# Splitting the last round of the pairwise-product pipeline into two half-width steps and moving one more field's products to the Pool engine

A Trainium2 kernel in raw Bass, reviewed for correctness before it was run.

## The reference

~~~python
import numpy as np
import jax
import jax.numpy as jnp
def _softmax(x, axis=-1):
    return jax.nn.softmax(x, axis=axis)
def _gelu(x):
    return jax.nn.gelu(x, approximate=True)
def _silu(x):
    return jax.nn.silu(x)
def _sigmoid(x):
    return jax.nn.sigmoid(x)
def _layernorm(x, axis=-1, eps=1e-05):
    m = jnp.mean(x, axis=axis, keepdims=True)
    v = jnp.var(x, axis=axis, keepdims=True)
    return (x - m) / jnp.sqrt(v + eps)
def _scatter_add(tgt, idx, src, axis=0):
    return tgt.at[idx].add(src)
def _segment_sum(src, seg, n):
    return jax.ops.segment_sum(src, seg, n)
kernel_name = 'mk_rec_standalone_d1_rec_r8_b08e5a'
def setup_inputs(seed: int=0):
    np.random.seed(seed)
    _w = jnp.asarray
    def _rec_inputs():
        import jax
        import jax.numpy as jnp
        _rk = jax.random.key(seed)
        r_dense_inputs = -0.00338568 + 1.0005 * jax.random.normal(jax.random.fold_in(_rk, 1), (2048, 13), jnp.float32)
        r_sparse_inputs = jnp.stack([jax.random.randint(jax.random.fold_in(jax.random.fold_in(_rk, 2), 0), (2048,), 2, 12500, jnp.int32), jax.random.randint(jax.random.fold_in(jax.random.fold_in(_rk, 2), 1), (2048,), 1, 99999, jnp.int32), jax.random.randint(jax.random.fold_in(jax.random.fold_in(_rk, 2), 2), (2048,), 0, 12500, jnp.int32), jax.random.randint(jax.random.fold_in(jax.random.fold_in(_rk, 2), 3), (2048,), 5, 12500, jnp.int32), jax.random.randint(jax.random.fold_in(jax.random.fold_in(_rk, 2), 4), (2048,), 20, 99993, jnp.int32), jax.random.randint(jax.random.fold_in(jax.random.fold_in(_rk, 2), 5), (2048,), 0, 99993, jnp.int32), jax.random.randint(jax.random.fold_in(jax.random.fold_in(_rk, 2), 6), (2048,), 2, 99999, jnp.int32), jax.random.randint(jax.random.fold_in(jax.random.fold_in(_rk, 2), 7), (2048,), 2, 99995, jnp.int32), jax.random.randint(jax.random.fold_in(jax.random.fold_in(_rk, 2), 8), (2048,), 0, 99999, jnp.int32), jax.random.randint(jax.random.fold_in(jax.random.fold_in(_rk, 2), 9), (2048,), 2, 99986, jnp.int32), jax.random.randint(jax.random.fold_in(jax.random.fold_in(_rk, 2), 10), (2048,), 4, 99999, jnp.int32), jax.random.randint(jax.random.fold_in(jax.random.fold_in(_rk, 2), 11), (2048,), 15, 99999, jnp.int32), jax.random.randint(jax.random.fold_in(jax.random.fold_in(_rk, 2), 12), (2048,), 0, 99989, jnp.int32), jax.random.randint(jax.random.fold_in(jax.random.fold_in(_rk, 2), 13), (2048,), 5, 99990, jnp.int32), jax.random.randint(jax.random.fold_in(jax.random.fold_in(_rk, 2), 14), (2048,), 2, 99996, jnp.int32), jax.random.randint(jax.random.fold_in(jax.random.fold_in(_rk, 2), 15), (2048,), 3, 99994, jnp.int32), jax.random.randint(jax.random.fold_in(jax.random.fold_in(_rk, 2), 16), (2048,), 0, 99998, jnp.int32), jax.random.randint(jax.random.fold_in(jax.random.fold_in(_rk, 2), 17), (2048,), 13, 99998, jnp.int32), jax.random.randint(jax.random.fold_in(jax.random.fold_in(_rk, 2), 18), (2048,), 10, 12498, jnp.int32), jax.random.randint(jax.random.fold_in(jax.random.fold_in(_rk, 2), 19), (2048,), 0, 99999, jnp.int32), jax.random.randint(jax.random.fold_in(jax.random.fold_in(_rk, 2), 20), (2048,), 0, 99995, jnp.int32), jax.random.randint(jax.random.fold_in(jax.random.fold_in(_rk, 2), 21), (2048,), 1, 99998, jnp.int32), jax.random.randint(jax.random.fold_in(jax.random.fold_in(_rk, 2), 22), (2048,), 1, 99997, jnp.int32), jax.random.randint(jax.random.fold_in(jax.random.fold_in(_rk, 2), 23), (2048,), 2, 99989, jnp.int32), jax.random.randint(jax.random.fold_in(jax.random.fold_in(_rk, 2), 24), (2048,), 6, 12500, jnp.int32), jax.random.randint(jax.random.fold_in(jax.random.fold_in(_rk, 2), 25), (2048,), 2, 99995, jnp.int32)], axis=1)
        return (r_dense_inputs, r_sparse_inputs)
    r_dense_inputs, r_sparse_inputs = _rec_inputs()
    def _L0_rec_setup():
        import jax, jax.numpy as jnp
        import numpy as np
        FIELD_NUM = 26
        N_DENSE = 13
        EMBED_DIM = 32
        VOCAB = 12500
        HIDDEN = [256, 128, 64]
        BATCH = 2048
        key = jax.random.key(seed)
        ks = jax.random.split(key, 10)
        u = lambda k, shape, s=0.05: jax.random.uniform(k, shape, jnp.float32, -s, s)
        dense_inputs = jax.random.normal(ks[0], (BATCH, N_DENSE), jnp.float32)
        sparse_inputs = jax.random.randint(ks[1], (BATCH, FIELD_NUM), 0, VOCAB, jnp.int64)
        tables = u(ks[2], (FIELD_NUM, VOCAB, EMBED_DIM))
        w_z = u(ks[3], (FIELD_NUM, EMBED_DIM, HIDDEN[0]))
        w_p = u(ks[4], (FIELD_NUM, FIELD_NUM, HIDDEN[0]))
        l_b = u(ks[5], (HIDDEN[0],))
        W1 = u(ks[6], (HIDDEN[0] + N_DENSE, HIDDEN[1]))
        b1 = jnp.zeros((HIDDEN[1],), jnp.float32)
        Wf = u(ks[7], (HIDDEN[1], 1))
        bf = jnp.zeros((1,), jnp.float32)
        return dict(dense_inputs=dense_inputs, sparse_inputs=sparse_inputs, tables=tables, w_z=w_z, w_p=w_p, l_b=l_b, W1=W1, b1=b1, Wf=Wf, bf=bf)
    _L0_rec_all = _L0_rec_setup()
    _L0_rec_in = {k: v for k, v in _L0_rec_all.items() if k in ('tables', 'w_z', 'w_p', 'l_b', 'W1', 'b1', 'Wf', 'bf')}
    del _L0_rec_all
    return {'r_dense_inputs': r_dense_inputs, 'r_sparse_inputs': r_sparse_inputs, 'L0_rec_tables': _L0_rec_in['tables'], 'L0_rec_w_z': _L0_rec_in['w_z'], 'L0_rec_w_p': _L0_rec_in['w_p'], 'L0_rec_l_b': _L0_rec_in['l_b'], 'L0_rec_W1': _L0_rec_in['W1'], 'L0_rec_b1': _L0_rec_in['b1'], 'L0_rec_Wf': _L0_rec_in['Wf'], 'L0_rec_bf': _L0_rec_in['bf']}
def reference(r_dense_inputs, r_sparse_inputs, L0_rec_tables, L0_rec_w_z, L0_rec_w_p, L0_rec_l_b, L0_rec_W1, L0_rec_b1, L0_rec_Wf, L0_rec_bf):
    import jax
    import jax.numpy as jnp
    def _L0_rec_ref(dense_inputs, sparse_inputs, tables, w_z, w_p, l_b, W1, b1, Wf, bf):
        import jax, jax.numpy as jnp
        import numpy as np
        FIELD_NUM = 26
        N_DENSE = 13
        EMBED_DIM = 32
        VOCAB = 12500
        HIDDEN = [256, 128, 64]
        BATCH = 2048
        embed = tables[jnp.arange(FIELD_NUM)[None, :], sparse_inputs]
        z = embed
        p = jnp.einsum('bfe,bge->bfg', embed, embed)
        l_z = jnp.einsum('bfe,feh->bh', z, w_z)
        l_p = jnp.einsum('bfg,fgh->bh', p, w_p)
        l_1 = jax.nn.relu(jnp.concatenate([l_z + l_p + l_b, dense_inputs], axis=-1))
        h = jax.nn.relu(l_1 @ W1 + b1)
        return jax.nn.sigmoid(h @ Wf + bf)
    y = _L0_rec_ref(r_dense_inputs, r_sparse_inputs, L0_rec_tables, L0_rec_w_z, L0_rec_w_p, L0_rec_l_b, L0_rec_W1, L0_rec_b1, L0_rec_Wf, L0_rec_bf)
    return y
_drawn_inputs = setup_inputs
def setup_inputs(seed=0):
    import zlib
    import numpy as np
    out = dict(_drawn_inputs(seed))
    spreads = {'L0_rec_b1': (0.0, 0.668)}
    factors = {'r_dense_inputs': 7.863,
     'L0_rec_tables': 8.0,
     'L0_rec_w_z': 8.0,
     'L0_rec_w_p': 8.0,
     'L0_rec_l_b': 8.0,
     'L0_rec_W1': 6.393,
     'L0_rec_Wf': 7.371}
    for name, (base, spread) in spreads.items():
        noise = np.random.default_rng([zlib.crc32(name.encode()), seed]).standard_normal(out[name].shape)
        drawn = base * np.exp(spread * noise) if base else spread * noise
        out[name] = jnp.asarray(drawn.astype(out[name].dtype))
    for name, factor in factors.items():
        out[name] = (out[name] * factor).astype(out[name].dtype)
    return out
~~~

## The kernel before

This version passed the check below.

~~~python
from contextlib import ExitStack
import concourse.bass as bass
from concourse import mybir
F32 = mybir.dt.float32
I32 = mybir.dt.int32
U32 = mybir.dt.uint32
ALU = mybir.AluOpType
ACT = mybir.ActivationFunctionType
AX = mybir.AxisListType
P = 128
Q = 32
BANK = 512
DMA = 16
WHOLE = ([(0, 4), (4, 8), (8, 12), (12, 14), (14, 16)] + [(f, f + 1) for f in range(16, 26)],
         [(0, 4), (4, 8), (8, 10), (10, 12), (12, 13), (13, 14)] + [(f, f + 1) for f in range(14, 26)])
FINE = [(0, 4), (4, 6), (6, 8), (8, 10), (10, 12)] + [(f, f + 1) for f in range(12, 26)]
STEPS = [(g, 0, 4) + WHOLE for g in range(3)]
STEPS += [(3, 0, 4, FINE, FINE)]
PAIRS = 351
def pnn_kernel(nc, dense, sparse, tables, w_z, w_low, w_high, l_b, W1, b1, Wf, bf, out):
    BATCH, NF = sparse.shape
    ND = dense.shape[1]
    _, VOCAB, E = tables.shape
    NP, H = w_low.shape
    H1 = W1.shape[1]
    TILES = BATCH // P
    PER = P // E
    CH = (NF + PER - 1) // PER
    LAST = NF - PER * (CH - 1)
    HALVES = H // P
    QUADS = P // Q
    K = BANK // P
    ROUNDS = TILES // K
    FIRST_TILES = K
    LAST_STEP = len(STEPS) - 1
    UNITS_TO = [sum(len(step[3]) for step in STEPS[:i]) for i in range(len(STEPS) + 1)]
    STAGES_TO = [sum(len(step[4]) for step in STEPS[:i]) for i in range(len(STEPS) + 1)]
    MOVED = CH - 1
    BLOCKS = 3
    PLACES = 3
    BLOCK = PLACES * Q
    LATE = LAST * E
    EARLY = NP - (P - LATE)
    TAIL = BLOCKS
    PAIR_MOVES = [(0, 2), (2, 3), (TAIL, TAIL + 1)]
    NPM = len(PAIR_MOVES)
    COPIES = 3
    POOL_STAGE = len(STEPS[LAST_STEP][4]) - 2
    POOL_TILES = (STEPS[LAST_STEP][2] - STEPS[LAST_STEP][1]) // 2
    PART = BANK // 2
    PRODS = 4
    def pairs_before(g):
        return g * (g + 1) // 2
    def stage_pairs(i, s):
        first, end = STEPS[i][4][s]
        return pairs_before(end) - pairs_before(first)
    def chunk_fields(j):
        return LAST if j == CH - 1 else PER
    def chunk_rows(j):
        return E * chunk_fields(j)
    def unit_of(i, f):
        return next(u for u, (first, end) in enumerate(STEPS[i][3]) if first <= f < end)
    def pair_move_of(c):
        return next(m for m, (first, end) in enumerate(PAIR_MOVES) if first <= c < end)
    def block_rows(c):
        return min(EARLY - BLOCK * c, BLOCK) if c < TAIL else P
    def is_first(i):
        return i == 0 or STEPS[i - 1][0] < STEPS[i][0]
    def is_last(i):
        return i == LAST_STEP or STEPS[i + 1][0] > STEPS[i][0]
    def last_step(g):
        return next(i for i in range(len(STEPS)) if STEPS[i][0] == g and is_last(i))
    def stage_of(i, f):
        return next(s for s, (first, end) in enumerate(STEPS[i][4]) if first <= f < end)
    NPAIRS = pairs_before(NF)
    MOST = max((k1 - k0) * stage_pairs(i, s) for i, (g, k0, k1, units, stages) in enumerate(STEPS) for s in range(len(stages)))
    assert E == Q and PER == QUADS and BATCH % (P * K) == 0 and ND <= Q and H1 == P
    assert NPAIRS == NP == PAIRS and BLOCK * (BLOCKS - 1) < EARLY <= BLOCK * BLOCKS and LATE == 2 * Q
    assert all(units[-1][1] == stages[-1][1] == NF for g, k0, k1, units, stages in STEPS)
    table_rows = tables.rearrange("f v e -> (f v) e")
    with ExitStack() as ctx:
        def sb(name, shape, dt=F32):
            return ctx.enter_context(nc.sbuf_tensor(name, shape, dt))
        def ps(name, shape):
            return ctx.enter_context(nc.psum_tensor(name, shape, F32))
        def sem(name):
            return ctx.enter_context(nc.semaphore(name))
        raw = sb("raw", [P, TILES, NF], I32)
        wrap = sb("wrap", [P, TILES, NF])
        bounded = sb("bounded", [P, TILES, NF])
        field_start = sb("field_start", [P, NF], I32)
        which = sb("which", [P, TILES, NF], U32)
        ident = sb("ident", [P, P])
        dense_in = sb("dense_in", [P, TILES, Q])
        dense_T = sb("dense_T", [ND, ROUNDS, QUADS, K, Q])
        wz = sb("wz", [P, MOVED, H])
        w_pair = sb("w_pair", [P, TAIL + 1, H])
        w_back = sb("w_back", [P, TAIL + 1, H])
        w1 = sb("w1", [P, HALVES, H1])
        w1_dense = sb("w1_dense", [ND, H1])
        wf = sb("wf", [H1, 1])
        lb_col = sb("lb_col", [P, HALVES])
        b1_col = sb("b1_col", [H1, 1])
        bf_one = sb("bf_one", [1, 1])
        rows = sb("rows", [P, 2, K, NF, E])
        field_rows = sb("field_rows", [P, MOVED, QUADS, K, Q])
        prod = sb("prod", [P, PRODS, MOST * E])
        pairs = sb("pairs", [P, K, NP])
        pairs_T = sb("pairs_T", [P, TAIL + 1, K, PLACES, Q])
        pair_rows = sb("pair_rows", [P, TAIL + 1, QUADS, K, Q])
        hidden0 = sb("hidden0", [P, HALVES, BANK])
        hidden1 = sb("hidden1", [H1, BANK])
        scores = sb("scores", [1, BATCH])
        ps_copy = ps("ps_copy", [P, COPIES, BANK])
        ps_h0 = ps("ps_h0", [P, HALVES, BANK])
        ps_h1 = ps("ps_h1", [P, BANK])
        ps_end = ps("ps_end", [P, BANK])
        ps_turn = ps("ps_turn", [P, K, P])
        raw_in = sem("raw_in")
        rest_in = sem("rest_in")
        dense_loaded = sem("dense_loaded")
        wz_in = sem("wz_in")
        w_pair_in = sem("w_pair_in")
        mlp_in = sem("mlp_in")
        start_made = sem("start_made")
        ident_zero = sem("ident_zero")
        ident_made = sem("ident_made")
        wrap_made = sem("wrap_made")
        bounded_made = sem("bounded_made")
        which_made = sem("which_made")
        dense_zeroed = sem("dense_zeroed")
        w_pair_made = sem("w_pair_made")
        dense_turned = sem("dense_turned")
        dense_made = sem("dense_made")
        landed = [[sem(f"landed_{i}_{u}") for u in range(len(step[3]))] for i, step in enumerate(STEPS)]
        copied = sem("copied")
        multiplied = sem("multiplied")
        summed = sem("summed")
        pool_multiplied = sem("pool_multiplied")
        pool_added = sem("pool_added")
        pool_summed = sem("pool_summed")
        rows_turned = sem("rows_turned")
        rows_laid = sem("rows_laid")
        pairs_turned = sem("pairs_turned")
        pairs_laid = sem("pairs_laid")
        tail_turned = sem("tail_turned")
        lz_summed = sem("lz_summed")
        lp_summed = sem("lp_summed")
        hidden0_made = sem("hidden0_made")
        half_summed = sem("half_summed")
        half_made = sem("half_made")
        part_made = sem("part_made")
        h1_summed = sem("h1_summed")
        hidden1_made = sem("hidden1_made")
        logit_made = sem("logit_made")
        scored = sem("scored")
        stored = sem("stored")
        MLP_LOADS = 6
        PAIR_END = [BLOCK * PAIR_MOVES[0][1], BLOCK * PAIR_MOVES[1][1], NP]
        FIELD_END = [next(g for g in range(NF) if pairs_before(g + 1) >= end) for end in PAIR_END]
        def copies(i, u):
            g, k0, k1, units, stages = STEPS[i]
            first, end = units[u]
            return ps_copy[:, (UNITS_TO[i] + u) % COPIES, 0:(end - first) * (k1 - k0) * E]\
                .rearrange("p (f k e) -> p f k e", k=k1 - k0, e=E)
        def products(i, s):
            g, k0, k1, units, stages = STEPS[i]
            return prod[:, (STAGES_TO[i] + s) % PRODS, 0:(k1 - k0) * stage_pairs(i, s) * E]\
                .rearrange("p (k n e) -> p k n e", k=k1 - k0, e=E)
        def has_landed(engine, i, u):
            g, k0, k1, units, stages = STEPS[i]
            engine.wait_ge(landed[i][u], DMA * (k1 - k0) * (units[u][1] - units[u][0]))
        block = ctx.enter_context(nc.Block())
        @block.sync
        def _(sp):
            indices = sparse.rearrange("(p t) f -> p t f", t=TILES)
            sp.dma_start(raw[:, 0:FIRST_TILES, :], indices[:, 0:FIRST_TILES, :]).then_inc(raw_in, DMA)
            sp.dma_start(raw[:, FIRST_TILES:, :], indices[:, FIRST_TILES:, :]).then_inc(rest_in, DMA)
            sp.wait_ge(dense_zeroed, 1)
            sp.dma_start(dense_in[:, :, 0:ND], dense.rearrange("(p t) d -> p t d", t=TILES)).then_inc(dense_loaded, DMA)
            wz_rows = w_z.rearrange("f e h -> (f e) h")
            sp.dma_start(wz[:, :, :], wz_rows[0:MOVED * P, :].rearrange("(j p) h -> p j h", p=P)).then_inc(wz_in, DMA)
            sp.dma_start(w_pair[0:LATE, TAIL, :], wz_rows[MOVED * P:, :]).then_inc(wz_in, DMA)
            for w, w_dram in ((w_pair, w_low), (w_back, w_high)):
                sp.dma_start(w[0:BLOCK, 0:BLOCKS, :], w_dram[0:BLOCK * BLOCKS, :].rearrange("(c p) h -> p c h", p=BLOCK))\
                    .then_inc(w_pair_in, DMA)
                sp.dma_start(w[LATE:P, TAIL, :], w_dram[EARLY:NP, :]).then_inc(w_pair_in, DMA)
            sp.dma_start(w1[:, :, :], W1[0:H, :].rearrange("(c p) n -> p c n", p=P)).then_inc(mlp_in, DMA)
            sp.dma_start(w1_dense[:, :], W1[H:H + ND, :]).then_inc(mlp_in, DMA)
            sp.dma_start(wf[:, :], Wf[:, :]).then_inc(mlp_in, DMA)
            with nc.allow_non_contiguous_dma(reason="bias columns, a few hundred values"):
                sp.dma_start(lb_col[:, :], l_b.rearrange("(c p) -> p c", p=P)).then_inc(mlp_in, DMA)
                sp.dma_start(b1_col[:, :], b1.rearrange("(p o) -> p o", o=1)).then_inc(mlp_in, DMA)
            sp.dma_start(bf_one[:, :], bf.rearrange("(p o) -> p o", o=1)).then_inc(mlp_in, DMA)
            sp.wait_ge(scored, ROUNDS + 1)
            sp.dma_start(out.rearrange("b o -> o b"), scores[:, :]).then_inc(stored, DMA)
            sp.wait_ge(stored, DMA)
        @block.gpsimd
        def _(pool):
            nc.gpsimd.iota(field_start[:, :], pattern=[[VOCAB, NF]], base=0, channel_multiplier=0)\
                .then_inc(start_made, 1)
            nc.gpsimd.memset(ident[:, :], 0.0).then_inc(ident_zero, 1)
            pool.wait_ge(ident_zero, 1)
            nc.gpsimd.affine_select(out=ident[:, :], in_=ident[:, :], compare_op=ALU.not_equal, fill=1.0, base=0,
                                    pattern=[[-1, P]], channel_multiplier=1).then_inc(ident_made, 1)
            for i, (g, k0, k1, units, stages) in enumerate(STEPS):
                if i == 0:
                    pool.wait_ge(which_made, 1)
                if i == 1:
                    pool.wait_ge(which_made, 2)
                if g >= 2 and is_first(i):
                    pool.wait_ge(multiplied, STAGES_TO[last_step(g - 2) + 1])
                    pool.wait_ge(rows_turned, CH * (last_step(g - 2) + 1))
                for f in range(NF):
                    for k in range(k0, k1):
                        t = K * g + k
                        nc.gpsimd.indirect_dma_start(
                            rows[:, g % 2, k, f, :], None, table_rows,
                            bass.IndirectOffsetOnAxis(ap=which[:, t, f:f + 1], axis=0),
                        ).then_inc(landed[i][unit_of(i, f)], DMA)
            i = LAST_STEP
            group, k0, k1, units, stages = STEPS[i]
            for s in range(POOL_STAGE, len(stages)):
                low = 0 if s < len(stages) - 1 else k1 - k0 - POOL_TILES
                first, end = stages[s]
                has_landed(pool, i, unit_of(i, end - 1))
                pool.wait_ge(summed, STAGES_TO[i] + s - PRODS + 1)
                for g in range(first, end):
                    at = pairs_before(g) - pairs_before(first)
                    own = rows[:, group % 2, k0 + low:k1, g, :].rearrange("p k (o e) -> p k o e", o=1)
                    ins = nc.gpsimd.tensor_tensor(products(i, s)[:, low:, at:at + g + 1, :],
                                                  own.broadcast_to([P, k1 - k0 - low, g + 1, E]),
                                                  rows[:, group % 2, k0 + low:k1, 0:g + 1, :], ALU.mult)
                ins.then_inc(pool_multiplied, 1)
            low = k1 - k0 - POOL_TILES
            part = products(i, len(stages) - 1)[:, low:, :, :]
            for added, wide in enumerate((E // 2, E // 4, E // 8, E // 16)):
                if added:
                    pool.wait_ge(pool_added, added)
                else:
                    pool.wait_ge(pool_multiplied, len(stages) - POOL_STAGE)
                nc.gpsimd.tensor_tensor(part[:, :, :, 0:wide], part[:, :, :, 0:wide], part[:, :, :, wide:2 * wide],
                                        ALU.add).then_inc(pool_added, 1)
            pool.wait_ge(pool_added, 4)
            nc.gpsimd.tensor_tensor(pairs[:, k0 + low:k1, pairs_before(NF - 1):].rearrange("p k (n o) -> p k n o", o=1),
                                    part[:, :, :, 0:1], part[:, :, :, 1:2], ALU.add).then_inc(pool_summed, 1)
        @block.vector
        def _(dve):
            def indices(n, first, end):
                part = (slice(None), slice(first, end), slice(None))
                nc.vector.tensor_scalar(wrap[part], raw[part], 0.0, float(VOCAB), ALU.is_lt, ALU.mult)\
                    .then_inc(wrap_made, 1)
                dve.wait_ge(wrap_made, n)
                nc.vector.scalar_tensor_tensor(out=bounded[part], in0=raw[part], scalar=float(VOCAB - 1),
                                               in1=wrap[part], op0=ALU.min, op1=ALU.add).then_inc(bounded_made, 1)
                dve.wait_ge(bounded_made, n)
                starts = field_start[:, :].rearrange("p (o f) -> p o f", o=1).broadcast_to([P, end - first, NF])
                nc.vector.scalar_tensor_tensor(out=which[part], in0=bounded[part], scalar=0.0, in1=starts,
                                               op0=ALU.max, op1=ALU.add).then_inc(which_made, 1)
            def multiply(i, s):
                group, k0, k1, units, stages = STEPS[i]
                n = STAGES_TO[i] + s
                first, end = stages[s]
                shared = i == LAST_STEP and s == len(stages) - 1
                dve.wait_ge(copied, UNITS_TO[i] + unit_of(i, end - 1) + 1 - (len(stages) - 1 - POOL_STAGE if shared else 0))
                if n >= PRODS:
                    dve.wait_ge(summed, n - PRODS + 1)
                k1 -= POOL_TILES if shared else 0
                for g in range(first, end):
                    u = unit_of(i, g)
                    own = copies(i, u)[:, g - units[u][0], 0:k1 - k0, :].rearrange("p k (o e) -> p k o e", o=1)
                    at = pairs_before(g) - pairs_before(first)
                    ins = nc.vector.tensor_tensor(products(i, s)[:, 0:k1 - k0, at:at + g + 1, :],
                                                  own.broadcast_to([P, k1 - k0, g + 1, E]),
                                                  rows[:, group % 2, k0:k1, 0:g + 1, :], ALU.mult)
                ins.then_inc(multiplied, 1)
            def add_up(i, s):
                group, k0, k1, units, stages = STEPS[i]
                n = STAGES_TO[i] + s
                first, end = (pairs_before(g) for g in stages[s])
                tiles = k1 - k0
                if i == LAST_STEP and s == len(stages) - 1:
                    dve.wait_ge(multiplied, STAGES_TO[i] + POOL_STAGE + 1)
                    tiles -= POOL_TILES
                elif i == LAST_STEP and s >= POOL_STAGE:
                    dve.wait_ge(pool_multiplied, s - POOL_STAGE + 1)
                else:
                    dve.wait_ge(multiplied, n + 1)
                if group and is_first(i) and s == 0:
                    dve.wait_ge(pairs_turned, NPM * i)
                    dve.wait_ge(tail_turned, i)
                nc.vector.tensor_reduce(pairs[:, k0:k0 + tiles, first:end], products(i, s)[:, 0:tiles, :, :], AX.X, ALU.add)\
                    .then_inc(summed, 1)
            def turn_pairs(i, m):
                group, k0, k1, units, stages = STEPS[i]
                first, end = PAIR_MOVES[m]
                dve.wait_ge(summed, STAGES_TO[i] + stage_of(i, FIELD_END[m]) + 1)
                if i == LAST_STEP and m == NPM - 1:
                    dve.wait_ge(pool_summed, 1)
                if group and is_first(i):
                    dve.wait_ge(pairs_laid, NPM * (group - 1) + m + 1)
                if first < TAIL:
                    nc.vector.transpose(pairs_T[:, first:end, k0:k1, :, :].rearrange("p c k u b -> p k c (u b)"),
                                        pairs[:, k0:k1, BLOCK * first:BLOCK * end].rearrange("p k (c x) -> p k c x", x=BLOCK))\
                        .then_inc(pairs_turned, 1)
                else:
                    nc.vector.transpose(pairs_T[:, TAIL, k0:k1, 0:LAST, :].rearrange("p k u b -> p k (u b)"),
                                        pairs[:, k0:k1, EARLY:NP]).then_inc(pairs_turned, 1)
            def lay_tail(i):
                group, k0, k1, units, stages = STEPS[i]
                if group and is_first(i):
                    dve.wait_ge(lp_summed, (TAIL + 1) * group)
                for u in range(LAST):
                    for q in range(QUADS // 2):
                        ins = nc.vector.transpose(pair_rows[LATE + Q * u:LATE + Q * (u + 1), TAIL, q, k0:k1, :],
                                                  pairs[Q * q:Q * (q + 1), k0:k1, EARLY + Q * u:EARLY + Q * (u + 1)])
                ins.then_inc(tail_turned, 1)
            def make_hidden0_half(r):
                dve.wait_ge(half_summed, HALVES)
                nc.vector.tensor_scalar(hidden0[:, 1, :], ps_h0[:, 1, :], lb_col[:, 1:2], 0.0, ALU.add, ALU.max)\
                    .then_inc(half_made, 1)
            def make_hidden1_part():
                dve.wait_ge(h1_summed, ROUNDS + 1)
                dve.wait_ge(logit_made, ROUNDS - 1)
                nc.vector.tensor_scalar(hidden1[:, PART:], ps_end[:, 0:PART], b1_col[:, 0:1], 0.0, ALU.add, ALU.max)\
                    .then_inc(part_made, 1)
            dve.wait_ge(raw_in, DMA)
            dve.wait_ge(start_made, 1)
            indices(1, 0, FIRST_TILES)
            nc.vector.memset(dense_in[:, :, :], 0.0).then_inc(dense_zeroed, 1)
            dve.wait_ge(rest_in, DMA)
            indices(2, FIRST_TILES, TILES)
            dve.wait_ge(dense_turned, 1)
            for u in range(K):
                ins = nc.vector.tensor_scalar(dense_T[:, :, :, u, :],
                                              ps_end[Q * u:Q * u + ND, :].rearrange("d (r q b) -> d r q b", q=QUADS, b=Q),
                                              0.0, None, ALU.max)
            ins.then_inc(dense_made, 1)
            dve.wait_ge(w_pair_in, 4 * DMA)
            nc.vector.tensor_tensor(w_pair[0:BLOCK, 0:BLOCKS, :], w_pair[0:BLOCK, 0:BLOCKS, :],
                                    w_back[0:BLOCK, 0:BLOCKS, :], ALU.add)
            nc.vector.tensor_tensor(w_pair[LATE:P, TAIL, :], w_pair[LATE:P, TAIL, :], w_back[LATE:P, TAIL, :], ALU.add)\
                .then_inc(w_pair_made, 1)
            for i, (g, k0, k1, units, stages) in enumerate(STEPS):
                for s in range(len(stages) + 1):
                    if s < len(stages) and (i < LAST_STEP or s < POOL_STAGE or s == len(stages) - 1):
                        multiply(i, s)
                    if s:
                        add_up(i, s - 1)
                        for m in range(NPM):
                            if stage_of(i, FIELD_END[m]) == s - 1:
                                turn_pairs(i, m)
                lay_tail(i)
            make_hidden0_half(ROUNDS - 1)
            make_hidden1_part()
        @block.scalar
        def _(act):
            def copy_fields(i, u):
                g, k0, k1, units, stages = STEPS[i]
                first, end = units[u]
                n = UNITS_TO[i] + u - COPIES
                if n >= 0:
                    before = next(b for b in range(len(STEPS)) if n < UNITS_TO[b + 1])
                    last = STEPS[before][3][n - UNITS_TO[before]][1] - 1
                    act.wait_ge(multiplied, STAGES_TO[before] + stage_of(before, last) + 1)
                has_landed(act, i, u)
                nc.scalar.copy(copies(i, u), rows[:, g % 2, k0:k1, first:end, :].rearrange("p k f e -> p f k e")).then_inc(copied, 1)
            def lay_rows(i, j):
                g, k0, k1, units, stages = STEPS[i]
                n = chunk_rows(j)
                act.wait_ge(rows_turned, CH * i + j + 1)
                if g and is_first(i):
                    if j < MOVED:
                        act.wait_ge(lz_summed, MOVED * (g - 1) + j + 1)
                    else:
                        act.wait_ge(lp_summed, (TAIL + 1) * g)
                places = field_rows[0:n, j, :, k0:k1, :] if j < MOVED else pair_rows[0:n, TAIL, :, k0:k1, :]
                nc.scalar.copy(places, ps_turn[0:n, k0:k1, :].rearrange("p k (q b) -> p q k b", b=Q)).then_inc(rows_laid, 1)
            def lay_pairs(r, m, u):
                first, end = PAIR_MOVES[m]
                if u == 0:
                    act.wait_ge(pairs_turned, NPM * last_step(r) + m + 1)
                    if r:
                        act.wait_ge(lp_summed, (TAIL + 1) * (r - 1) + end)
                for q in range(QUADS):
                    ins = nc.scalar.copy(pair_rows[Q * u:Q * (u + 1), first:end, q, :, :],
                                         pairs_T[Q * q:Q * (q + 1), first:end, :, u, :])
                if u == PLACES - 1:
                    ins.then_inc(pairs_laid, 1)
            def lay_last_pairs(i):
                g, k0, k1, units, stages = STEPS[i]
                act.wait_ge(pairs_turned, NPM * (i + 1))
                if g and is_first(i):
                    act.wait_ge(lp_summed, (TAIL + 1) * g)
                for u in range(LAST):
                    for q in range(QUADS // 2, QUADS):
                        ins = nc.scalar.copy(pair_rows[LATE + Q * u:LATE + Q * (u + 1), TAIL, q, k0:k1, :],
                                             pairs_T[Q * q:Q * (q + 1), TAIL, k0:k1, u, :])
                ins.then_inc(pairs_laid, 1)
            def make_hidden0(r):
                if r == 0:
                    act.wait_ge(mlp_in, DMA * MLP_LOADS)
                else:
                    act.wait_ge(h1_summed, r)
                if r < ROUNDS - 1:
                    act.wait_ge(lp_summed, (TAIL + 1) * (r + 1))
                else:
                    act.wait_ge(half_summed, 1)
                for h in range(HALVES if r < ROUNDS - 1 else 1):
                    nc.scalar.activation(hidden0[:, h, :], ps_h0[:, h, :], ACT.Relu, bias=lb_col[:, h:h + 1])\
                        .then_inc(hidden0_made, 1)
            def make_hidden1(r):
                act.wait_ge(h1_summed, r + 1)
                if r:
                    act.wait_ge(logit_made, r)
                columns = slice(0, PART if r == ROUNDS - 1 else BANK)
                nc.scalar.activation(hidden1[:, columns], ps_h1[:, columns], ACT.Relu, bias=b1_col[:, 0:1])\
                    .then_inc(hidden1_made, 1)
            def make_scores(r):
                act.wait_ge(logit_made, r + 1)
                places = scores[:, :].rearrange("o (q b t) -> o q t b", q=QUADS, t=TILES)[:, :, K * r:K * (r + 1), :]
                nc.scalar.activation(places, ps_end[0:1, :].rearrange("o (q t b) -> o q t b", q=QUADS, b=Q), ACT.Sigmoid,
                                     bias=bf_one[:, 0:1]).then_inc(scored, 1)
            def make_scores_part(p):
                act.wait_ge(logit_made, ROUNDS + p)
                half = QUADS // 2
                places = scores[:, :].rearrange("o (q b t) -> o q t b", q=QUADS, t=TILES)\
                    [:, half * p:half * (p + 1), K * (ROUNDS - 1):, :]
                nc.scalar.activation(places, ps_copy[0:1, p, 0:PART].rearrange("o (q t b) -> o q t b", q=half, b=Q), ACT.Sigmoid,
                                     bias=bf_one[:, 0:1]).then_inc(scored, 1)
            for i, (g, k0, k1, units, stages) in enumerate(STEPS):
                laid = 0
                for u, (first, end) in enumerate(units):
                    if i < LAST_STEP or first < stages[POOL_STAGE][0] or end == NF:
                        copy_fields(i, u)
                    if i and u == 0:
                        lay_last_pairs(i - 1)
                    if g and is_first(i):
                        if u == 0:
                            make_hidden0(g - 1)
                        if u == 1:
                            make_hidden1(g - 1)
                        if u == 2:
                            make_scores(g - 1)
                    while PER * laid + chunk_fields(laid) <= first:
                        lay_rows(i, laid)
                        laid += 1
                    if is_last(i) and 22 <= first < 25:
                        lay_pairs(g, 0, first - 22)
                for j in range(laid, CH):
                    lay_rows(i, j)
                if is_last(i):
                    for u in range(PLACES):
                        lay_pairs(g, 1, u)
            lay_last_pairs(LAST_STEP)
            make_hidden0(ROUNDS - 1)
            make_hidden1(ROUNDS - 1)
            for p in range(HALVES):
                make_scores_part(p)
        @block.tensor
        def _(pe):
            pe.wait_ge(ident_made, 1)
            pe.wait_ge(dense_loaded, DMA)
            for g in range(TILES // QUADS):
                ins = nc.tensor.transpose(ps_end[:, g * P:(g + 1) * P],
                                          dense_in[:, QUADS * g:QUADS * (g + 1), :].rearrange("p t d -> p (t d)"),
                                          ident[:, :])
            ins.then_inc(dense_turned, 1)
            pe.wait_ge(dense_made, 1)
            def turn_rows(i, j):
                g, k0, k1, units, stages = STEPS[i]
                n = chunk_fields(j)
                for u in range(unit_of(i, PER * j), unit_of(i, PER * j + n - 1) + 1):
                    has_landed(pe, i, u)
                if i or j:
                    pe.wait_ge(rows_laid, CH * i + j)
                for k in range(k0, k1):
                    ins = nc.tensor.transpose(ps_turn[0:E * n, k, :],
                                              rows[:, g % 2, k, PER * j:PER * j + n, :].rearrange("p f e -> p (f e)"),
                                              ident[:, :])
                ins.then_inc(rows_turned, 1)
            def sum_lz(r, j):
                if r == 0 and j == 0:
                    pe.wait_ge(wz_in, DMA * 2)
                if r and j == 0:
                    pe.wait_ge(hidden0_made, HALVES * r)
                pe.wait_ge(rows_laid, CH * last_step(r) + j + 1)
                for h in range(HALVES):
                    ins = nc.tensor.matmul(ps_h0[:, h, :], wz[:, j, h * P:(h + 1) * P],
                                           field_rows[:, j, :, :, :].rearrange("p q t b -> p (q t b)"),
                                           start=(j == 0), stop=False)
                ins.then_inc(lz_summed, 1)
            def sum_lp(r, c):
                if r == 0 and c == 0:
                    pe.wait_ge(w_pair_made, 1)
                pe.wait_ge(pairs_laid, NPM * r + pair_move_of(c) + 1)
                if c == TAIL:
                    pe.wait_ge(rows_laid, CH * (last_step(r) + 1))
                    pe.wait_ge(tail_turned, last_step(r) + 1)
                n = block_rows(c)
                for h in range(HALVES):
                    ins = nc.tensor.matmul(ps_h0[:, h, :], w_pair[0:n, c, h * P:(h + 1) * P],
                                           pair_rows[0:n, c, :, :, :].rearrange("p q t b -> p (q t b)"),
                                           start=False, stop=(c == TAIL))
                    if r == ROUNDS - 1 and c == TAIL:
                        ins.then_inc(half_summed, 1)
                if r < ROUNDS - 1 or c < TAIL:
                    ins.then_inc(lp_summed, 1)
            def sum_dense(r):
                if r == 0:
                    pe.wait_ge(mlp_in, DMA * MLP_LOADS)
                else:
                    pe.wait_ge(hidden1_made, r)
                columns = dense_T[:, r, :, :, :].rearrange("d q t b -> d (q t b)")
                if r < ROUNDS - 1:
                    nc.tensor.matmul(ps_h1[:, :], w1_dense[:, :], columns, start=True, stop=False)
                else:
                    pe.wait_ge(scored, r)
                    nc.tensor.matmul(ps_h1[:, 0:PART], w1_dense[:, :], columns[:, 0:PART], start=True, stop=False)
                    nc.tensor.matmul(ps_end[:, 0:PART], w1_dense[:, :], columns[:, PART:], start=True, stop=False)
            def sum_h1(r):
                for h in range(HALVES):
                    pe.wait_ge(hidden0_made, HALVES * r + h + 1)
                    ins = nc.tensor.matmul(ps_h1[:, :], w1[:, h, :], hidden0[:, h, :], start=False, stop=(h == HALVES - 1))
                ins.then_inc(h1_summed, 1)
            def sum_h1_parts():
                for h in range(HALVES):
                    if h:
                        pe.wait_ge(half_made, 1)
                    else:
                        pe.wait_ge(hidden0_made, HALVES * (ROUNDS - 1) + 1)
                    for p in range(HALVES):
                        bank = ps_end if p else ps_h1
                        ins = nc.tensor.matmul(bank[:, 0:PART], w1[:, h, :], hidden0[:, h, PART * p:PART * (p + 1)],
                                               start=False, stop=(h == HALVES - 1))
                        if h == HALVES - 1:
                            ins.then_inc(h1_summed, 1)
            def sum_logit_part(p):
                if p:
                    pe.wait_ge(part_made, 1)
                else:
                    pe.wait_ge(hidden1_made, ROUNDS)
                    pe.wait_ge(multiplied, STAGES_TO[LAST_STEP + 1] - 1)
                nc.tensor.matmul(ps_copy[0:1, p, 0:PART], wf[:, :], hidden1[:, PART * p:PART * (p + 1)], start=True, stop=True)\
                    .then_inc(logit_made, 1)
            def sum_logit(r):
                pe.wait_ge(hidden1_made, r + 1)
                if r:
                    pe.wait_ge(scored, r)
                nc.tensor.matmul(ps_end[0:1, :], wf[:, :], hidden1[:, :], start=True, stop=True).then_inc(logit_made, 1)
            for i, (r, k0, k1, units, stages) in enumerate(STEPS):
                if not is_last(i):
                    for j in range(CH):
                        turn_rows(i, j)
                    continue
                for j in range(MOVED):
                    turn_rows(i, j)
                    if j:
                        sum_lz(r, j - 1)
                    if j == 2:
                        sum_dense(r)
                for c in range(*PAIR_MOVES[0]):
                    sum_lp(r, c)
                turn_rows(i, MOVED)
                sum_lz(r, MOVED - 1)
                for c in range(*PAIR_MOVES[1]):
                    sum_lp(r, c)
                sum_lp(r, TAIL)
                if r < ROUNDS - 1:
                    sum_h1(r)
                    sum_logit(r)
            sum_h1_parts()
            for p in range(HALVES):
                sum_logit_part(p)
_INS = ['r_dense_inputs', 'r_sparse_inputs', 'L0_rec_tables', 'L0_rec_w_z', 'w_low', 'w_high', 'L0_rec_l_b',
        'L0_rec_W1', 'L0_rec_b1', 'L0_rec_Wf', 'L0_rec_bf']
def kernel(**inputs):
    import numpy as _np
    import concourse.bacc as _bacc
    from concourse import mybir as _mybir
    from concourse.bass_utils import run_bass_kernel_spmd as _run
    w_p = _np.asarray(inputs['L0_rec_w_p'])
    places = [(f, g) for g in range(w_p.shape[0]) for f in range(g + 1)]
    w_low = _np.zeros((PAIRS, w_p.shape[2]), w_p.dtype)
    w_high = _np.zeros_like(w_low)
    for i, (f, g) in enumerate(places):
        w_low[i] = w_p[f, g]
        if f < g:
            w_high[i] = w_p[g, f]
    laid = dict(inputs, w_low=w_low, w_high=w_high)
    nc = _bacc.Bacc("TRN2", target_bir_lowering=False, num_devices=1)
    arrays, args = {}, []
    for name in _INS:
        a = _np.ascontiguousarray(laid[name])
        arrays[f"in_{name}"] = a
        args.append(nc.dram_tensor(f"in_{name}", a.shape, _mybir.dt.from_np(a.dtype), kind="ExternalInput").ap())
    batch = inputs['r_dense_inputs'].shape[0]
    args.append(nc.dram_tensor("out_0", (batch, 1), _mybir.dt.float32, kind="ExternalOutput").ap())
    pnn_kernel(nc, *args)
    r = _run(nc, [arrays], core_ids=[0])
    return r.results[0]["out_0"]
~~~

## The change

The last group of four batch tiles is processed in two steps instead of one: tiles 2 and 3 first in coarse field units (`LEAD`), then tiles 0 and 1 in the fine units. The work left after the final gather is then half as wide, which should shorten the tail of the kernel. Pool now multiplies the last three stages of the final step, sharing the very last one with Vector, and `early_tail_laid` reports the first half-step's tail copy so that the round-based `pairs_laid` counts stay unchanged.

~~~diff
--- before.py
+++ after.py
@@ -14,9 +14,10 @@
 WHOLE = ([(0, 4), (4, 8), (8, 12), (12, 14), (14, 16)] + [(f, f + 1) for f in range(16, 26)],
          [(0, 4), (4, 8), (8, 10), (10, 12), (12, 13), (13, 14)] + [(f, f + 1) for f in range(14, 26)])
 FINE = [(0, 4), (4, 6), (6, 8), (8, 10), (10, 12)] + [(f, f + 1) for f in range(12, 26)]
 STEPS = [(g, 0, 4) + WHOLE for g in range(3)]
-STEPS += [(3, 0, 4, FINE, FINE)]
+LEAD = [(0, 4), (4, 8)] + [(f, f + 2) for f in range(8, 26, 2)]
+STEPS += [(3, 2, 4, LEAD, LEAD), (3, 0, 2, FINE, FINE)]
 PAIRS = 351
 def pnn_kernel(nc, dense, sparse, tables, w_z, w_low, w_high, l_b, W1, b1, Wf, bf, out):
     BATCH, NF = sparse.shape
     ND = dense.shape[1]
@@ -44,9 +45,9 @@
     TAIL = BLOCKS
     PAIR_MOVES = [(0, 2), (2, 3), (TAIL, TAIL + 1)]
     NPM = len(PAIR_MOVES)
     COPIES = 3
-    POOL_STAGE = len(STEPS[LAST_STEP][4]) - 2
+    POOL_STAGE = len(STEPS[LAST_STEP][4]) - 3
     POOL_TILES = (STEPS[LAST_STEP][2] - STEPS[LAST_STEP][1]) // 2
     PART = BANK // 2
     PRODS = 4
     def pairs_before(g):
@@ -143,8 +144,9 @@
         rows_laid = sem("rows_laid")
         pairs_turned = sem("pairs_turned")
         pairs_laid = sem("pairs_laid")
         tail_turned = sem("tail_turned")
+        early_tail_laid = sem("early_tail_laid")
         lz_summed = sem("lz_summed")
         lp_summed = sem("lp_summed")
         hidden0_made = sem("hidden0_made")
         half_summed = sem("half_summed")
@@ -395,9 +397,9 @@
                 for u in range(LAST):
                     for q in range(QUADS // 2, QUADS):
                         ins = nc.scalar.copy(pair_rows[LATE + Q * u:LATE + Q * (u + 1), TAIL, q, k0:k1, :],
                                              pairs_T[Q * q:Q * (q + 1), TAIL, k0:k1, u, :])
-                ins.then_inc(pairs_laid, 1)
+                ins.then_inc(pairs_laid if is_last(i) else early_tail_laid, 1)
             def make_hidden0(r):
                 if r == 0:
                     act.wait_ge(mlp_in, DMA * MLP_LOADS)
                 else:
@@ -496,8 +498,10 @@
                 pe.wait_ge(pairs_laid, NPM * r + pair_move_of(c) + 1)
                 if c == TAIL:
                     pe.wait_ge(rows_laid, CH * (last_step(r) + 1))
                     pe.wait_ge(tail_turned, last_step(r) + 1)
+                    if r == ROUNDS - 1:
+                        pe.wait_ge(early_tail_laid, 1)
                 n = block_rows(c)
                 for h in range(HALVES):
                     ins = nc.tensor.matmul(ps_h0[:, h, :], w_pair[0:n, c, h * P:(h + 1) * P],
                                            pair_rows[0:n, c, :, :, :].rearrange("p q t b -> p (q t b)"),
@@ -539,9 +543,9 @@
                 if p:
                     pe.wait_ge(part_made, 1)
                 else:
                     pe.wait_ge(hidden1_made, ROUNDS)
-                    pe.wait_ge(multiplied, STAGES_TO[LAST_STEP + 1] - 1)
+                    pe.wait_ge(multiplied, STAGES_TO[LAST_STEP] + POOL_STAGE + 1)
                 nc.tensor.matmul(ps_copy[0:1, p, 0:PART], wf[:, :], hidden1[:, PART * p:PART * (p + 1)], start=True, stop=True)\
                     .then_inc(logit_made, 1)
             def sum_logit(r):
                 pe.wait_ge(hidden1_made, r + 1)
~~~

## The check

The check is the build for the chip, then a run in the instruction-level simulator with its race detector on. The run must end, and the outputs must be finite and agree with the reference within bounds. The ways it can end:

A. it passes
B. a data race: two accesses to the same memory (SBUF, PSUM or DRAM) that nothing orders, a PSUM bank conflict among them
C. a semaphore race: a wait that different increments can meet, or an increment or clear that is not ordered with a wait and can change what the wait sees
D. deadlock or hang: instructions wait on each other for ever, whether the build finds the cycle, the simulator stops, or the run times out
E. NaN or inf turns up in an output or on the way
F. wrong values: finite, but they differ from the reference by more than the check allows
G. a read of memory that was never written or still holds another tile's data, or an access out of bounds
H. the build refuses the kernel: no space, an operand or instruction that the hardware rules do not allow, or a check of the builder such as low-precision accumulation
I. the chip stops the program with an error

## The review, before the run

The step tables become `UNITS_TO` = 0,15,30,45,56,75 and `STAGES_TO` = 0,18,36,54,65,84. `LAST_STEP` is 4, `POOL_STAGE` is 16 (field 23), `POOL_TILES` is 1, `CH` is 7. Step 3 is first but not last of group 3; step 4 is last but not first.

**`multiplied` and `copied` in step 4.** Scalar skips units 16 and 17, so `copied` ends at 56+16+1 = 73. Vector's shared stage waits for 56+18+1-2 = 73. Vector multiplies stages 0..15 and 18, so `multiplied` ends at 65+17 = 82. Both `add_up` of stage 18 and `sum_logit_part` wait for exactly 82.

**`ps_copy` banks.** Unit 18 has index 74, bank 2. Its previous user is index 71 (field 22), and the wait is `multiplied` >= 81, which Vector reaches after stage 15. Step 4 unit 0 replaces index 53 (fields 20-21 of step 3) and waits for 63. The final logits use banks 0 and 1 after 82. Safe.

**`prod` slots.** Pool stages 16, 17, 18 are n = 81, 82, 83 and wait for `summed` >= 78, 79, 80, exactly their previous users' sums. In stage 18 Vector writes tile 0 and Pool tile 1. `MOST` stays 104; `LEAD`'s widest stage is 51*2 = 102.

**Pool counts.** `pool_multiplied` reaches 3, matching `len(stages) - POOL_STAGE`. Vector waits for 1 and 2 at stages 16 and 17. `turn_pairs(4, 1)` ends at field 23, now Pool's stage; it follows `add_up` 16 and waits for `summed` >= 82. The tail turn waits for `pool_summed`.

**`pairs` and `pairs_T`.** Step 3 waits for `pairs_turned` 9, `tail_turned` 3 and `pairs_laid` 7..9, then writes tiles 2:4. Step 4 has no such waits, but Vector has already passed them and writes tiles 0:2. Pool's write to tile 1 follows `summed` 80, hence also those waits.

**`field_rows` and `pair_rows`.** Step 3 waits for `lz_summed` >= 13..18 and `lp_summed` >= 12. Step 4 is later on the same engines and writes the other tiles. `sum_lz(3, j)` waits for `rows_laid` >= 28+j+1, covering both steps.

**`pairs_laid`.** Group 3 gives 10, 11, 12, because `lay_last_pairs(3)` increments `early_tail_laid` instead. `sum_lp` waits for those values, and for `early_tail_laid` 1 on the tail. `tail_turned` reaches 5 = `last_step(3) + 1`. Without the new semaphore, the count would have been one ahead.

**`ps_turn`.** `turn_rows(4, 0)` waits for `rows_laid` >= 28, the end of step 3.

**Deadlock.** Scalar at step 4 unit 0 copies before `lay_last_pairs(3)` waits for `pairs_turned` 12. Vector reaches 12 from step 3 copies already made. `lay_tail(3)` needs `lp_summed` 12, whose inputs come from step 3 unit 0. The hidden-layer calls are guarded by `is_first`, so they do not repeat. `lay_pairs(3, 0, u)` still runs at firsts 22, 23, 24, since the loop visits skipped units. No cycle found.

**Gathers.** Step 3 waits for `multiplied` 36 and `rows_turned` 14, freeing all of buffer 1; step 4 inherits that. `has_landed` scales with `k1 - k0`.

**Least trusted place.** Pool stage 16 reads fields 0..23, but waits only for field 23's landing plus `summed` 78, which proves fields up to 20. Fields 21 and 22 rest on gather order in one queue. Vector's stage 18 likewise reads field 24 on the strength of field 25's landing. The passing version had the same shape: Pool read 22 and 23 behind 24's landing, and Vector read 24 behind 25's. The Trainium skill's DMA page does not promise general completion order, but the check accepted this pattern, and the new gap is no wider.

**Resources and shapes.** About 114 semaphores, 8 PSUM banks and unchanged SBUF. In the two half steps copies take at most 256 columns. Size-one tile dimensions slice and broadcast consistently. All four tiles of `field_rows` and `pair_rows` are written before use. Numerics: only the reduction tree for one tile's field 25 is Pool's, as before in kind.

A 0.90, B 0.04, C 0.01, D 0.02, E 0.003, F 0.012, G 0.005, H 0.008, I 0.002.
Forecast: A.

## The result

The version passed the check. It also gave the right result on a Trainium2 chip.

## An earlier try

An earlier version of this change deadlocked:

~~~text
DeadlockException: Deadlock detected!
simulate(): machine quiescent with 15 timeline(s) still parked — deadlock:
  core 0 I-2386: parked on SemWait { wait: SyncWait { sync_type: semaphore, id: 211, ant_name: Some("logit_made"), wait_mode: sem_ge_imm, wait_value: Some(4), wait_reg: None }, receive_overhead_ns: 8 }
  core 0 I-2388: parked on DeviceAcquire { device: Engine { engine: Activation, component: WAIT_STAGE }, role: OTHER, parts: DeviceParts { mask: 65535, mode: 0 } }
  core 0 I-2791: parked on DeviceAcquire { device: Engine { engine: PE, component: WAIT_STAGE }, role: OTHER, parts: DeviceParts { mask: 65535, mode: 0 } }
  core 0 I-2791: parked on SemWait { wait: SyncWait { sync_type: semaphore, id: 192, ant_name: Some("multiplied"), wait_mode: sem_ge_imm, wait_value: Some(83), wait_reg: None }, receive_overhead_ns: 29 }
  core 0 I-2793: parked on DeviceAcquire { device: Engine { engine: PE, component: WAIT_STAGE }, role: OTHER, parts: DeviceParts { mask: 65535, mode: 0 } }
  core 0 I-2797: parked on DeviceAcquire { device: Engine { engine: Activation, component: WAIT_STAGE }, role: OTHER, parts: DeviceParts { mask: 65535, mode: 0 } }
[cut]
~~~

From that version to this one:

~~~diff
--- before.py
+++ after.py
@@ -544,7 +544,7 @@
                     pe.wait_ge(part_made, 1)
                 else:
                     pe.wait_ge(hidden1_made, ROUNDS)
-                    pe.wait_ge(multiplied, STAGES_TO[LAST_STEP + 1] - 1)
+                    pe.wait_ge(multiplied, STAGES_TO[LAST_STEP] + POOL_STAGE + 1)
                 nc.tensor.matmul(ps_copy[0:1, p, 0:PART], wf[:, :], hidden1[:, PART * p:PART * (p + 1)], start=True, stop=True)\
                     .then_inc(logit_made, 1)
             def sum_logit(r):
~~~

## Which parts matter

Each of these was run through the same check:

- the change without its part at lines 399 to 399 (from `ins.then_inc(pairs_laid, 1)`) of the kernel before: failed with a data race ("RaceCondition: Single-core race (core 0) / WRITE(pair_rows) without proper synchronization with prior op READ(pair_rows) which is PE instruction #200, but this WRITE is only synchronized with PE instructions through #192. / Prior Instruction I-2762 :  PE Matmult out=[dt.float32@ps_h0_set+512:[[1024, 128], [1, 512]]] in=[dt.float32@pair_rows_set:[[2048, 96], [1, 512]], dt.float32@w_pair_set+128:[[1024, 96], [1, 128]]] start_tensor_calc=False stop_tensor_calc=False tile_size=(128, 128) tile_position=(0, 0)  update:S[lp_summed]++1")
- the change without its part at lines 543 to 543 (from `pe.wait_ge(multiplied, STAGES_TO[LAST_STEP + 1] - 1)`) of the kernel before: deadlocked ("DeadlockException: Deadlock detected! / simulate(): machine quiescent with 15 timeline(s) still parked — deadlock: /   core 0 I-2386: parked on SemWait { wait: SyncWait { sync_type: semaphore, id: 211, ant_name: Some("logit_made"), wait_mode: sem_ge_imm, wait_value: Some(4), wait_reg: None }, receive_overhead_ns: 8 }")

## Why

The change adds one step, gives Pool one more stage, and routes one increment elsewhere. All three shift counts that waits depend on, and two of those places are settled by the runs with a part left out.

**`multiplied` at the end.** With `POOL_STAGE` at 16, Vector multiplies stages 0..15 and 18 of step 4. That is 17 increments on top of `STAGES_TO[4]` = 65, so the count ends at 82. The wait in `sum_logit_part` is now `STAGES_TO[LAST_STEP] + POOL_STAGE + 1` = 82.

The old form, `STAGES_TO[LAST_STEP + 1] - 1`, gives 83. It was right before because Vector then skipped exactly one stage: the count ended at 54 + 18 = 72, and the wait was 73 - 1 = 72.

The earlier try and the run without this part both deadlocked. PE's first `sum_logit_part` waits on `multiplied` 83 ahead of the matmul that raises `logit_made`. Scalar's first `make_scores_part` waits for `logit_made` 4, which only that matmul supplies. Vector has no further `multiplied` increment in its program, so this is a missing increment and not a cycle.

By the code, PE is already behind Vector's last multiply through `pairs_turned`, `pairs_laid` and the hidden layers. The wait then probably adds no order, yet a value one too high still stops the kernel. Removing the wait altogether is not run.

**`pairs_laid` per round.** `sum_lp` waits for `NPM * r + pair_move_of(c) + 1`, which for round 3 is 10, 11 and 12. Group 3 now calls `lay_last_pairs` twice. The line `ins.then_inc(pairs_laid if is_last(i) else early_tail_laid, 1)` keeps the first call out of the count.

Without it, `lay_last_pairs(3)` brings the count to 10 before `lay_pairs(3, 0, ...)` has run. PE's `sum_lp(3, 0)` may then start on blocks that Scalar is still writing. The run without line 399 failed with exactly such a race: a write of `pair_rows` against a PE read of 96 rows of block 0. In that variant nothing would raise `early_tail_laid` either, so the tail wait could never be met; the race stopped the run first.

**The other derived counts.** Scalar skips units 16 and 17, so `copied` ends at 56 + 17 = 73. Vector's shared stage waits for 56 + 18 + 1 - 2 = 73. `pool_multiplied` reaches 3, which is `len(stages) - POOL_STAGE`. These follow `POOL_STAGE` by formula. A slip in them is not run.

**Reuse across the two half steps.** Of the two half steps, only step 3 runs the first-step guards (`if group and is_first(i)`). Step 4 comes later on the same engines and fills tiles 0:2, while step 3 fills 2:4; Pool's share of step 4 follows Vector through its waits on `summed` 78 to 80. The rows buffer is freed for the whole group by `pool.wait_ge(multiplied, STAGES_TO[last_step(g - 2) + 1])` and the `rows_turned` wait beside it.

**What stays open.** The wait on `early_tail_laid` may be redundant, since the later `pairs_laid` 12 comes from the same Scalar queue; dropping it alone is not run. No run isolates the order of the gathers behind Pool's stage 16. No timing is shown, so whether the tail became shorter is unknown.

## On a chip

This version gave the right result on a Trainium2 chip, but one such result does not prove every order it relies on. Pool's stage 16 reads fields 21 and 22 behind the landing of field 23 and `summed` 78, by the code; the Trainium skill's page "DMA: Bandwidth & Descriptors" says that the ordering a kernel author has is a transfer's completion semaphore at its full count, and that placing two transfers on the same queue is no substitute. The simulator accepted that order, and the chip result shown agrees with it.

## The review in hindsight

The review forecast A and was right. The deciding step was the count: "`multiplied` ends at 65+17 = 82. Both `add_up` of stage 18 and `sum_logit_part` wait for exactly 82." That is the number on which the earlier try hung, with 83.

It also singled out the second critical place: "Without the new semaphore, the count would have been one ahead." It did not carry this on to the harm, which is PE reading block 0 of `pair_rows` before `lay_pairs` has written it. The run without line 399 showed that as a data race.

The place it trusted least, the gathers behind another field's landing, raised no report in the simulator and did not spoil the chip result. Its reservation about order remains fair.

## What to carry to other kernels

When work moves from one engine to another, recount every semaphore that the first engine raises and compare its final value with the highest wait on it; a wait written as a total minus a constant can go stale, and a wait above the final count hangs the kernel. When one trip is split into two, look for increments that waits count per round: an extra increment can let a reader start one stage early, which the race detector reported here. A wait that adds no order can still deadlock if its value is never reached.
